# A change to a kernel

A Trainium2 kernel in raw Bass. Each change is traced through the code before it is run; then its result is given, and at the end why.

## The inputs

From the reference program:

~~~python
kernel_name = 'mk_gnn_preln_d4_gnn_r8_5c6352'
~~~

The reference program's inputs, by name, type and shape:

~~~text
x: float32 [3750, 256]
src: int32 [63750]
dst: int32 [63750]
edge_attr_64: float32 [63750, 64]
edge_type_8: int32 [63750]
L0_gnn_conv_weights: float32 [8, 4, 256, 64]
L0_gnn_attn_l: float32 [8, 4, 64]
L0_gnn_attn_r: float32 [8, 4, 64]
L0_gnn_h_bias: float32 [256]
L1_gnn_W: float32 [256, 10]
L1_gnn_bias: float32 [10]
L1_gnn_cluster_emb: float32 [10, 256]
L2_gnn_eps: float32 []
L2_gnn_ee_w1: float32 [64, 256]
L2_gnn_ee_b1: float32 [256]
L2_gnn_ee_w2: float32 [256, 256]
L2_gnn_ee_b2: float32 [256]
L2_gnn_w1: float32 [256, 1024]
L2_gnn_b1: float32 [1024]
L2_gnn_g1: float32 [1024]
L2_gnn_be1: float32 [1024]
L2_gnn_w2: float32 [1024, 1024]
L2_gnn_b2: float32 [1024]
L2_gnn_g2: float32 [1024]
L2_gnn_be2: float32 [1024]
L2_gnn_w3: float32 [1024, 256]
L2_gnn_b3: float32 [256]
L2_gnn_bn_g: float32 [256]
L2_gnn_bn_b: float32 [256]
L3_gnn_gamma: float32 [256]
L3_gnn_beta: float32 [256]
L3_gnn_W_l: float32 [256, 256]
L3_gnn_b_l: float32 [256]
L3_gnn_W_r: float32 [256, 256]
~~~

## The kernel

This version passes the check below. Parts that the changes do not touch are left out, as marked.

~~~python
from contextlib import ExitStack
import concourse.bass as bass
from concourse import mybir
P = 128
F32 = mybir.dt.float32
BF16 = mybir.dt.bfloat16
I32 = mybir.dt.int32
ALU = mybir.AluOpType
ACT = mybir.ActivationFunctionType
AX = mybir.AxisListType.X
DVE = mybir.EngineType.DVE
PE = mybir.EngineType.PE
# ... lines 13 to 26 left out
def gnn(nc, x, src, dst, edge_attr, edge_type, conv_w, attn_l, attn_r, h_bias, gcn_w, gcn_b, cluster,
        eps, ee_w1, ee_b1, ee_w2, ee_b2, w1, b1, g1, be1, w2, b2, g2, be2, w3, b3, bn_g, bn_b,
        gamma, beta, w_l, b_l, w_r, out):
    N, D = x.shape
    E = src.shape[0]
    R, H, _, DH = conv_w.shape
# ... lines 33 to 35 left out
    ED = edge_attr.shape[1]
# ... lines 37 to 42 left out
    T = LB * LT
# ... lines 44 to 59 left out
    NE = T // 4
    K3 = 3 * K
    GR = 167
    a_d = nc.dram_tensor("a_d", (NPAD, AD), BF16).ap()
    rel_d = nc.dram_tensor("rel_d", (T * P,), BF16).ap()
    key_d = nc.dram_tensor("key_d", (T * P,), F32).ap()
    xb_d = nc.dram_tensor("xb_d", (NPAD, D), F32).ap()
    with ExitStack() as ctx:
        def sb(name, shape, dt=F32):
            return ctx.enter_context(nc.sbuf_tensor(name, shape, dt))
        def sem(name):
            return ctx.enter_context(nc.semaphore(name))
        PS = ctx.enter_context(nc.psum_tensor("PS", [P, 8, 512], F32))
        X = sb("X", [P, NT, D])
        SUMS = sb("SUMS", [P, 5, AW])
        SL = sb("SL", [P, 10, D])
        OHB = sb("OHB", [P, 1280])
        AL = sb("AL", [P, 2048])
        BG = sb("BG", [P, 15872])
        DREL = sb("DREL", [P, T + 5])
        IDXST = sb("IDXST", [P, T], I32)
        IDXS = sb("IDXS", [P, T], I32)
        BASE = sb("BASE", [1, T], I32)
        VAL = sb("VAL", [P, T], BF16)
        IDENT = sb("IDENT", [P, P])
        IOTA = sb("IOTA", [P, P])
        IOTP = sb("IOTP", [P, 2])
        EPSC = sb("EPSC", [P, 1])
        W1A = sb("W1A", [ED + 1, D])
        EW2 = sb("EW2", [P, 2, D])
        GW = sb("GW", [P, 2, K])
        CE = sb("CE", [K, D])
        CW = sb("CW", [P, K])
        GB = sb("GB", [P, K])
        STAT = sb("STAT", [P, 2, 12])
        XST = sb("XST", [P, NT, 6])
        MV = sb("MV", [P, NT, 2])
        RS = sb("RS", [P, NT])
        NBI = sb("NBI", [P, NT])
        DG = sb("DG", [P, NT])
        COL = sb("COL", [P, 16])
        COL8 = sb("COL8", [P, 4, KH])
        SM = sb("SM", [P, 2, 8])
        YM = sb("YM", [P, 2, 8])
        QC = sb("QC", [LT, 4, LB])
        QI = sb("QI", [LT, 2, LB], I32)
        ONES = sb("ONES", [P, P])
        ACC, HS = SUMS[:, 0:3, :], SUMS[:, 3:5, :]
        AG = SUMS[:, 1:3, :]
        DEG = SUMS[:, 0, :]
        B2C, B1C, CSUM, CB2, SC2 = COL[:, 0:2], COL[:, 2:4], COL[:, 4:6], COL[:, 6:8], COL[:, 8:9]
        ACF = ACC.rearrange("p a n -> p (a n)")
        HSF = HS.rearrange("p a n -> p (a n)")
        XF = X[:, :, :].rearrange("p t n -> p (t n)")
        SLF = SL[:, :, :].rearrange("p a n -> p (a n)")
        WALL = ACF[:, 0:4096].rearrange("p (c n) -> p c n", c=2)
        ATT = ACF[:, 4096:8192].rearrange("p (i n) -> p i n", i=2)
        STAGE = ACF[:, 4096:4096 + 2 * R * RW].rearrange("p (i r n) -> p i r n", i=2, r=R)
        D80 = ACF[0:HB_, 8256:8256 + NS * P].bitcast(I32).rearrange("p (b e) -> p b e", e=P)
        TF, STF = (HSF[0:LT, 5280 + 512 * i:5792 + 512 * i] for i in range(2))
        RELQ = HSF[0:LT, 6304:6560].bitcast(BF16)
        KFR, KBR, JNR = (HSF[0:1, 5280 + 264 * i:5544 + 264 * i].bitcast(BF16)[:, 0:NS * (NB + 1)]
                         .rearrange("o (b k) -> o b k", b=NS) for i in range(3))
        DI, SI, TI = (SLF[0:LT, 512 * i:512 * i + 512].bitcast(I32) for i in range(3))
        DF, SF = (SLF[0:LT, 1536 + 512 * i:2048 + 512 * i] for i in range(2))
        RELF = SLF[0:LT, 0:512]
        TM = HSF[:, 0:T * R].rearrange("p (t r) -> p t r", r=R)
        OHT = HSF[:, 4000:5280].bitcast(BF16).rearrange("p (h q e) -> p h q e", h=2, q=2)
        ELS = HSF[:, 6560:6560 + NT * RH].rearrange("p (t r) -> p t r", r=RH)
        CONT = SLF[0:HB_, 0:1614].bitcast(BF16)[:, 0:NS * (P + 1)].rearrange("p (b e) -> p b e", b=NS)
        HB = SLF[:, 1664:1664 + D]
        EXT = SLF[:, 1920:1920 + 2 * NB * (H + 1)].rearrange("p (i k c) -> p i k c", i=2, k=NB)
        SEL = SLF[0:HB_, 2120:2504].rearrange("p (c n) -> p c n", c=3)
        ET = XF[:, 0:HB_]
        FS, MX, GX = (XF[0:HB_, 128 + P * i:256 + P * i] for i in range(3))
        ARG, EXS = XF[0:HB_, 512:513 + P], XF[0:HB_, 704:705 + P]
        SFR, SBR, KF4, KB4 = (XF[0:1, 896 + 128 * i:896 + 128 * i + H * (NB + 1)] for i in range(4))
        CFB = XF[0:1, 1408:1408 + 2 * HB_].rearrange("o (i n) -> o i n", i=2)
        FOLLOWS, FOLLOWED, JOINS = (XF[0:1, 1600 + 264 * i:1864 + 264 * i].bitcast(BF16)[:, 0:NS * (NB + 1)]
                                    .rearrange("o (b k) -> o b k", b=NS) for i in range(3))
        SOFT_TILES = 10
        H3 = 3 * (H + 1)
        EXW = 65
        EXB = [v.bitcast(BF16) for v in (SLF[:, 1664:1839], BG[:, 15600:15775])]
        EXR = XF[:, 7528:7528 + NB * (H + 1)].rearrange("p (k c) -> p k c", k=NB)
        DEN = OHB[:, 0:NT * (H + 1)].rearrange("p (t c) -> p t c", t=NT)
        RDN = OHB[:, 1024:1024 + NT * H].rearrange("p (t h) -> p t h", h=H)
        CT = 3
        SOON = CT * IT
        CB = 20
        LEAD = 85
        NG = 3
        GT = NT // NG
        HOME_LAG = GT + 3
        KEY, MULT = XF[:, 2560:2560 + T], XF[:, 3060:3060 + T]
        KEYT = HSF[0:LT, 6816:7328]
        SAME = XF[:, 3560:3688].bitcast(BF16).rearrange("p (i n) -> p i n", i=2)
        BROW = OHB[0:1, 320:320 + T]
        RING = BG[:, 0:3 * NB * RW].rearrange("p (i k n) -> p i k n", i=3, k=NB)
        HT = BG[:, 0:2 * NPAD].rearrange("p (c n) -> p c n", c=2)
        SA = BG[:, 2 * NPAD:15872]
        RB = [v.bitcast(BF16).rearrange("p (h e) -> p h e", h=2) for v in (SA[:, 6144:6784], SA[:, 7296:7936])]
        QR = SA[0:1, 6784:6784 + T].bitcast(I32)
        TMP = OHB[:, 0:10 * RH].rearrange("p (h n) -> p h n", h=2)
        ER = SA[:, 2048:2048 + NT * RH]
        ERB = SA[:, 3200:3200 + (NT + 1) * 3 * RH // 2].bitcast(BF16)
        AW_ = SA[:, 3072:3200].rearrange("p (c n) -> p c n", c=2)
        JR, WR, KR, LR = (BG[0:1, 512 * i:512 * i + T + 1] for i in range(4))
        HTR = BG[:, 15360:15872].rearrange("p (i c n) -> p i c n", i=2, c=2)
        HT1 = BG[:, 0:NT * D].rearrange("p (i c n) -> p i c n", i=NT, c=2)
        CSR = AL[:, D:2 * D].rearrange("p (c n) -> p c n", c=2)
        OH = OHB[:, :].rearrange("p (k n) -> p k n", k=10)
        OHBF = OHB[:, :].bitcast(BF16).rearrange("p (k n two) -> p k n two", k=10, two=2)
        EA = [XF[:, 3688 + 256 * i:3944 + 256 * i].rearrange("p (k n) -> p k n", k=4) for i in range(3)]
        EAT = [XF[0:ED + 1, 4456 + 512 * i:4968 + 512 * i].rearrange("p (k n) -> p k n", k=4) for i in range(2)]
        HM = [XF[:, 5480 + 1024 * i:6504 + 1024 * i].rearrange("p (k n) -> p k n", k=4) for i in range(2)]
        FIRST = BG[0:LT, 3584:3584 + LB * NPAD // 2].bitcast(BF16).rearrange("p (b n) -> p b n", b=LB)
        OWN, OWNR = (BG[0:LT, 11264 + LB * K * i:11264 + LB * K * (i + 1)].rearrange("p (b k) -> p b k", b=LB)
                     for i in range(2))
        OWN3 = BG[0:LT, 11344:11344 + LB * K3 // 2].bitcast(BF16).rearrange("p (b a k) -> p b a k", b=LB, a=3)
        TILE0 = BG[0:LT, 11404:11404 + NT]
        ZOWN = BG[:, 11464:11464 + NT * K].rearrange("p (t k) -> p t k", k=K)
        YS = BG[:, 12300:12300 + NT * K3 // 2].bitcast(BF16).rearrange("p (t a k) -> p t a k", a=3, k=K)
        Y = BG[:, 12800:12800 + NT * K].rearrange("p (t k) -> p t k", k=K)
        Z = BG[:, 13100:13100 + NT * K].rearrange("p (t k) -> p t k", k=K)
        ZM = BG[:, 13400:13400 + NT]
        W1S = BG[:, 0:2048].rearrange("p (c n) -> p c n", c=2)
        BR = [BG[:, 2048:3072], BG[:, 3072:4096]]
        B3R, GNR, BNR = (BG[:, 4096 + D * i:4096 + D * (i + 1)] for i in range(3))
        W2S = BG[:, 4864:13056].rearrange("p (c n) -> p c n", c=KH)
        W3S = BG[:, 13056:15104].rearrange("p (c n) -> p c n", c=KH)
        STRS = [SLF[0:K, 0:20 * P], BG[0:K, 10240:10240 + 10 * P]]
        ZR = AL[:, :].rearrange("p (i n) -> p i n", i=2)
        H1T = SLF[:, 0:2048].rearrange("p (i c n) -> p i c n", i=2, c=KH)
        HIN = OHB[:, 0:512].rearrange("p (i c n) -> p i c n", i=2, c=2)
        H2R = OHB[:, 512:1024].rearrange("p (i n) -> p i n", i=2)
        WRAW = AG[:, 1, 0:1024].rearrange("p (w o n) -> p w o n", w=2, o=2)
        WLR = AG[:, 1, 1024:2048].rearrange("p (w c n) -> p w c n", w=2, c=2)
        BLR = AG[:, 1, 2048:2304]
        GMR, BTR = BG[:, 15104:15360], OHB[:, 1024:1280]
        HR = SLF[:, 2048:2560].rearrange("p (i n) -> p i n", i=2)
        PART = [HS[:, 0, 0:NPAD].bitcast(BF16), HS[:, 1, 0:NPAD].bitcast(BF16), AG[:, 0, 0:NPAD].bitcast(BF16)]
        ZRO = SA[:, 0:AD // 4].bitcast(BF16)
        KEY0, TCOL, MULT0 = SA[:, 1088:1088 + T], SA[:, 4688:4688 + T], SA[:, 5188:5188 + T]
        KEYR = SLF[:, 0:2 * CT * P].rearrange("p (i k n) -> p i k n", i=2, k=CT)
        SAME0 = SLF[:, 2 * CT * P:5 * CT * P // 2].bitcast(BF16).rearrange("p (k n) -> p k n", k=CT)
        IDENTB = IOTA[:, 0:P // 2].bitcast(BF16)
        SG = BG[:, 0:2 * NPAD].rearrange("p (c n) -> p c n", c=2)
        VB = OHB[:, 0:1024].rearrange("p (c n) -> p c n", c=2)
        VBK = OHB[0:K3, 0:512]
        REST = OHB[:, :].rearrange("p (t n) -> p t n", t=5)
        SPLIT3 = BG[:, 2048:13568].bitcast(BF16).rearrange("p (t a n) -> p t a n", t=NT, a=3)
        def slots(*places):
            return [v[:, o:o + 512].bitcast(BF16) for v, o in places]
        AR = [slots(*((BG, 512 * k) for k in range(7))),
              slots(*((AL, 512 * k) for k in range(4)), *((BG, 13568 + 512 * k) for k in range(3))),
              slots(*((SUMS[:, 2, :], 2304 + 512 * k) for k in range(2)), *((AL, 512 * k) for k in range(4)),
                    (SUMS[:, 2, :], 3328))]
        NR = 7
        GROUPS = [(1024 * g, min(1024, 512 + N - 1024 * g)) for g in range(-(-AD // 1024))]
        S = {}
        def s(name):
            if name not in S:
                S[name] = sem(name)
            return S[name]
        PSF = PS[:, :, :].rearrange("p a n -> p (a n)")
        SUM_AT = [PSF[:, 1024 * i + P:1024 * i + 6 * P] for i in range(3)]
        KEY_AT = [PSF[:, 1024 * i:1024 * i + P] for i in range(3)]
        a_set = [sem(f"a_set{k}") for k in range(4)]
        rows_in = [sem(f"rows_in{k}") for k in range(3)]
        PE_MARKS = {n: i + 1 for i, n in enumerate((
            "cw_ps", "base_ps", "f0_den", "n1_ps", "own_tp", "f1_tp", "w3_ps"))}
        DVE_MARKS = {n: i + 1 for i, n in enumerate((
            "relq_ready", "prep_ready", "aw_ready", "er_parts", "base_row", "er_all",
            "gat_start", "edge_start", "loop_done", "dg_in", "y_ready", "own_ready", "z_shift",
            "z_soft"))}
        PS_E = PS[0:HB_, 7, 0:P]
        PS_FIRST, PS_LAST = (PS[0:1, 7, 256 + i * H * (NB + 1):256 + (i + 1) * H * (NB + 1)] for i in range(2))
        PS_EX = PS[:, 7, 424:424 + HB_]
        PS_RESC = PS[:, 7, 504:507]
        PS_CARRY = PS[0:HB_, 7, 508:510]
        EDGE_TURN, EDGE_HIDDEN = PS[:, 6, 0:2 * P], PS[:, 6, :]
        PS_DEN = PS[:, 2, 0:NT * H3]
        PS_SUMS1 = [PS[:, i, 0:D] for i in range(2)]
        PS_ROW1 = [PS[:, 3 + i, 0:D] for i in range(2)]
        PS_LOGIT = PS[:, 5, 0:NT * K]
        PS_CB2 = PS[:, 6, 0:2]
        def adj(p, g, t):
            return (p * len(GROUPS) + g) * NT + t
        def adjacency_here(eng, p, g, t):
            n = adj(p, g, t)
            eng.wait_ge(s(f"a_in{n % NR}"), 16 * (n // NR + 1))
            return AR[p][n % NR]
        def mine(eng, ins, name, value):
            ins.then_inc(s(name), 1)
            eng.wait_ge(s(name), value)
        def pairs(eng, step=None, per=0):
            assert NJ % 3 == 0
            first = step.n if step else 0
            with eng.Fori(0, NJ // 3) as w:
                for b in range(3):
                    if step:
                        step.enter(3 * w + b, per)
                    yield 3 * w + b
                    if step:
                        assert step.n - first == per
                        step.n = first
            if step:
                step.n, step.u = first + NJ * per, None
        def counted_at(n):
            b, k = n // NB, n % NB
            c = SOON + CB * b + k * CB // NB
            new = (k + 1) * CB // NB > k * CB // NB
            return c if new and c < T else None
        def ring(t):
            return SL[:, t % 10, :]
        def bc(ap, shape):
            return ap.broadcast_to(shape)
        def rows(d, t):
            return d[bass.ds(t * P, P), :]
        block = ctx.enter_context(nc.Block())
        @block.sync
        def _(sp):
            def load(dst_ap, src_ap, name):
                sp.dma_start(dst_ap, src_ap).then_inc(s(name), 16)
            def row(ap, n):
                return ap.partition_broadcast(n)
            sp.wait_ge(s("edge_pads"), 4)
            for a, t in ((dst, DI), (src, SI), (edge_type, TI)):
                v = t.rearrange("t (b e) -> t b e", b=LB)
                load(v[:, 0:LB - 1, :], a[0:(LB - 1) * LT * P].rearrange("(b t e) -> t b e", b=LB - 1, e=P), "edges_in")
                n = EFULL - (LB - 1) * LT
                load(v[0:n, LB - 1, :], a[(LB - 1) * LT * P:EFULL * P].rearrange("(t e) -> t e", e=P), "edges_in")
                load(v[n:n + 1, LB - 1, 0:ETAIL], a[EFULL * P:E].rearrange("(o e) -> o e", o=1), "edges_in")
            for h in range(H):
                nb = (NS - 1) * NB
                k = EFULL - nb
                load(D80[h * NB:(h + 1) * NB, 0:NS - 1, :], dst[0:nb * P].rearrange("(b t e) -> t b e", b=NS - 1, e=P), "dst_in")
                load(D80[h * NB:h * NB + k, NS - 1, :], dst[nb * P:EFULL * P].rearrange("(t e) -> t e", e=P), "dst_in")
                load(D80[h * NB + k:h * NB + k + 1, NS - 1, 0:ETAIL], dst[EFULL * P:E].rearrange("(o e) -> o e", o=1),
                     "dst_in")
            load(X[:, 0:NT - 1, :], x[0:(NT - 1) * P, :].rearrange("(t p) d -> p t d", p=P), "x_in")
            sp.wait_ge(s("x_tail_zero"), 1)
            load(X[0:NTAIL, NT - 1, :], x[(NT - 1) * P:N, :], "x_in")
            for c in range(2):
                load(WALL[:, c, :].rearrange("p (r d) -> p r d", r=RH),
                     conv_w.rearrange("r h i d -> i (r h) d")[c * P:(c + 1) * P], "conv_in")
            load(ATT[:, 0, :], row(attn_l.rearrange("r h d -> (r h d)"), P), "conv_in")
            load(ATT[:, 1, :], row(attn_r.rearrange("r h d -> (r h d)"), P), "conv_in")
            with nc.allow_non_contiguous_dma(reason="small weight columns"):
                load(W1A[0:ED, :], ee_w1, "small_in")
                load(W1A[ED:ED + 1, :], ee_b1.rearrange("(o n) -> o n", o=1), "small_in")
                load(EW2[:, :, :], ee_w2.rearrange("(c p) n -> p c n", p=P), "small_in")
                load(GW[:, :, :], gcn_w.rearrange("(c p) n -> p c n", p=P), "small_in")
                load(CE[:, :], cluster, "small_in")
                load(GB[:, :], row(gcn_b, P), "small_in")
                load(B2C, ee_b2.rearrange("(c p) -> p c", p=P), "small_in")
                load(B1C, ee_b1.rearrange("(c p) -> p c", p=P), "small_in")
                load(SC2, eps.partition_broadcast(P), "small_in")
                for c in range(2):
                    load(ZR[:, 0, c * K:(c + 1) * K], cluster.rearrange("k (c p) -> c p k", p=P)[c], "small_in")
# ... lines 321 to 340 left out
            for v in range(NE):
# ... lines 342 to 397 left out
            for j in pairs(sp):
                for i in range(2):
                    sp.wait_ge(s(f"h2r_free{i}"), j + 1)
                    load(H2R[:, i, :], rows(h2_d, 2 * j + i), f"h2r_in{i}")
            for w, a in ((0, w_l), (1, w_r)):
                load(WRAW[:, w, :, :], a.rearrange("(o p) n -> p o n", p=P), "l3_in")
            load(BLR, row(b_l, P), "l3_in")
            assert {adj(2, 0, t) % NR for t in range(3)} == {0, 1, NR - 1}
            adjacency_from(2, 0, 3)
            for i in range(2):
                sp.wait_ge(s(f"m_y{i}"), NJ)
            adjacency_from(2, 3, every)
            for q in range(NT // 5):
                sp.wait_ge(s("o_ready"), 5 * q + 5)
                n = 5 if q < NT // 5 - 1 else 4
                load(out[5 * q * P:(5 * q + n) * P, :].rearrange("(t p) d -> p t d", p=P), X[:, 5 * q:5 * q + n, :], "out")
            load(out[(NT - 1) * P:N, :], X[0:NTAIL, NT - 1, :], "out")
            sp.wait_ge(s("out"), 16 * (NT // 5 + 1))
            for i in range(2):
                sp.wait_ge(s(f"stage_out{i}"), 16 * NJ)
        @block.gpsimd
        def _(pool):
            step = Steps(pool, s("pool_steps"))
            step(pool.memset(IDENT[:, :], 0.0))
            pool.affine_select(out=IDENT[:, :], in_=IDENT[:, :], compare_op=ALU.not_equal, fill=1.0, base=0,
                               pattern=[[-1, P]], channel_multiplier=1).then_inc(s("const_ready"), 1)
            pool.iota(IOTA[:, :], pattern=[[1, P]], base=0, channel_multiplier=0,
                      allow_small_or_imprecise_dtypes=True).then_inc(s("const_ready"), 1)
            pool.iota(IOTP[:, :], pattern=[[P, 2]], base=0, channel_multiplier=1,
                      allow_small_or_imprecise_dtypes=True).then_inc(s("const_ready"), 1)
            step(pool.memset(ZRO, 0.0))
            pool.iota(TCOL, pattern=[[1, T]], base=0, channel_multiplier=0,
                      allow_small_or_imprecise_dtypes=True).then_inc(s("zero_ready"), 1)
            pool.wait_ge(s("norm_scale"), 1)
            for t in range(NT):
                pool.dma_start(rows(a_d, t).rearrange("p (a n) -> p a n", a=2),
                               bc(ZRO.unsqueeze(1), [P, 2, AD // 2])).then_inc(s("a_zero"), 16)
            pool.wait_ge(s("n0_tp"), NT)
            step(pool.memset(SEL, 0.0))
            for a in range(3):
                step(pool.affine_select(out=SEL[:, 0, :], in_=SEL[:, 0, :], compare_op=ALU.not_equal, fill=1.0,
                                        base=NB * (a * (H + 1) + 1), pattern=[[-NB, P]], channel_multiplier=1))
            for c in range(2):
                v = SEL[:, 1 + c, :].rearrange("p (h n) -> p h n", h=2)
                step(pool.affine_select(out=v, in_=v, compare_op=ALU.not_equal, fill=1.0, base=-2 * NB * c,
                                        pattern=[[-NB, 2], [0, DH]], channel_multiplier=1))
            pool.memset(EXT, 1.0).then_inc(s("sel_ready"), 1)
            def scatter(t):
                pool.indirect_dma_start(
                    a_d.rearrange("n (w o) -> (n w) o", o=1), bass.IndirectOffsetOnAxis(ap=IDXS[:, t:t + 1], axis=0),
                    VAL[:, t:t + 1], None,
                ).then_inc(a_set[t % 4], 16)
            def gather(t):
                if t >= 3 * NB:
                    pool.wait_ge(s("agg_ps"), t - 3 * NB + 1 + 20)
                pool.indirect_dma_start(
                    RING[:, t // NB % 3, t % NB, :], None, feat_d.rearrange("n (r d) -> (n r) d", r=R),
                    bass.IndirectOffsetOnAxis(ap=IDXST[:, t:t + 1], axis=0),
                ).then_inc(rows_in[t // NB % 3], 16)
            pool.wait_ge(s("x_biased"), 1)
            pool.dma_start(xb_d.rearrange("(t p) d -> p t d", p=P), X[:, :, :]).then_inc(s("x_out"), 16)
            pool.wait_ge(s("a_zero"), 16 * NT)
            for t in range(SOON):
                if t % CT == 0:
                    pool.wait_ge(s("val_ready"), t // CT + 3)
                scatter(t)
            pool.wait_ge(s("dve_mark"), DVE_MARKS["er_all"])
            pool.wait_ge(s("idx_ready"), 2)
            for i in range(2):
                pool.wait_ge(s(f"stage_out{i}"), 16 * NJ)
            def scatter_late(n):
                if (n - SOON) % CB == 0:
                    pool.wait_ge(s("val_batch"), (n - SOON) // CB + 1)
                scatter(n)
            counted = SOON
            for t in range(T):
                gather(t)
                if t >= LEAD and (t - LEAD + 1) * 1 // 2 > (t - LEAD) * 1 // 2:
                    scatter_late(counted)
                    counted += 1
            for i, n in enumerate(range(counted, TR)):
                pool.wait_ge(s("agg_ps"), 20 + min(T - 3 * NB + 2 + i, T))
                scatter_late(n)
            pool.wait_ge(s("l3_d"), 7 * (NJ - 1) + 1)
            pool.memset(SG, 0.0).then_inc(s("acc_zero"), 1)
        @block.scalar
        def _(act):
            step = Steps(act, s("act_steps"))
            def rstd(l):
                act.wait_ge(s("norm_stats"), l + 1)
                act.activation(RS[:, :], MV[:, :, 1], ACT.Sqrt, bias=EPSC[:, 0:1]).then_inc(s("norm_sqrt"), 1)
                act.wait_ge(s("norm_scale"), l + 1)
            def norm_row(l, t):
                act.activation(ring(t), X[:, t, :], ACT.Relu, scale=RS[:, t:t + 1],
                               bias=NBI[:, t:t + 1]).then_inc(s(f"n{l}_hr"), 1)
            rstd(0)
            for t in range(NT):
                if t >= 10:
                    act.wait_ge(s("n0_tp"), t - 9)
                norm_row(0, t)
            act.wait_ge(s("small_in"), 16 * 15)
            act.activation(B1C, B1C, ACT.Relu).then_inc(s("b1_relu"), 1)
            act.wait_ge(s("elr_done"), 2 * 4)
            for t in range(NT):
                i = t % 2
                if t >= 2:
                    act.wait_ge(s(f"stage_out{i}"), 16 * (t // 2))
                act.activation(STAGE[:, i, :, D:RW], ELS[:, t, :].rearrange("p (r h) -> p r h", r=R),
                               ACT.Copy).then_inc(s("tab_el"), 1)
                for q in range(4):
                    act.wait_ge(s("tab_ps"), 4 * t + q + 1)
                    act.activation(STAGE[:, i, 2 * q:2 * q + 2, 0:D], PS[:, 4 + q, :].rearrange("p (r n) -> p r n", r=2),
                                   ACT.Copy).then_inc(s("tab_free"), 1)
                act.wait_ge(s("tab_free"), 4 * t + 8)
                act.wait_ge(s("tab_el"), t + 1)
                act.dma_start(rows(feat_d, t), STAGE[:, i, :, :].rearrange("p r n -> p (r n)")).then_inc(s(f"stage_out{i}"), 16)
            for i in range(2):
                act.wait_ge(s(f"stage_out{i}"), 16 * NJ)
            act.wait_ge(s("cont_ready"), 1)
            act.activation(SUMS[:, :, :].rearrange("p a n -> p (a n)"), bc(EPSC[:, 0:1], [P, 5 * AW]), ACT.Copy,
                           scale=0.0).then_inc(s("acc_zero"), 1)
            def soft_exp(b):
                act.wait_ge(s("e_shift"), b + 1)
                act.activation(EXS, ARG, ACT.Exp).then_inc(s("e_exp"), 1)
            def soft_take(b):
                act.wait_ge(s("ex_ps"), b + 1)
                act.activation(EXT[:, b % 2, :, 1:H + 1].rearrange("p k h -> p h k"),
                               PS_EX.rearrange("p (h k) -> p h k", h=H), ACT.Copy).then_inc(s("ex_sb"), 1)
            def edge_turned(v):
                act.wait_ge(s("ea_used"), v + 1)
                if v >= 2:
                    act.wait_ge(s("hid_ps"), 2 * (v - 1))
                turned = EDGE_TURN.rearrange("p (k n) -> p k n", k=2)
                act.activation(EAT[v % 2][0:ED, 0::2, :], turned[0:ED, :, :], ACT.Copy).then_inc(s("ea_t"), 1)
                act.activation(EAT[v % 2][0:ED, 1::2, :], turned[ED:2 * ED, :, :], ACT.Copy).then_inc(s("ea_t"), 1)
            def edge_relu(v, q):
                act.wait_ge(s("hid_ps"), 2 * v + q + 1)
                if v >= 2 and q == 0:
                    act.wait_ge(s("agg_ps"), 20 + 4 * (v - 1))
                act.activation(HM[v % 2][:, 2 * q:2 * q + 2, :], EDGE_HIDDEN.rearrange("p (k n) -> p k n", k=2),
                               ACT.Relu).then_inc(s("hid_ready"), 1)
            act.wait_ge(s("sel_ready"), 1)
            act.wait_ge(s("x_out"), 16)
            edge_turned(0)
            edge_turned(1)
            for q in range(2):
                edge_relu(0, q)
            soft_exp(0)
            soft_take(0)
            for b in range(NS):
                act.wait_ge(s("ex_sb"), b + 1)
                for k in range(NB):
                    v = (NB * b + k) // 4
                    if b + 1 < NS and k == 12:
                        soft_exp(b + 1)
                    for q in range(H):
                        m = RING[:, b % 3, k, q * DH:(q + 1) * DH]
                        last = act.activation(m, m, ACT.Copy, scale=EXT[:, b % 2, k, 1 + q:2 + q])
                    last.then_inc(s("msg_ready"), 1)
                    if k % 4 == 0 and v >= 1:
                        edge_relu(v, 1)
                    if k % 4 == 2 and v + 1 < NE:
                        edge_relu(v + 1, 0)
                    if k % 4 == 3 and v + 2 < NE:
                        edge_turned(v + 2)
                    if b + 1 < NS and k == 16:
                        soft_take(b + 1)
            def row_in(t):
                act.wait_ge(s("n1_tp"), t + 1)
                act.activation(HT1[:, t, :, :], PS_ROW1[t % 2].rearrange("p (c n) -> p c n", c=2),
                               ACT.Copy).then_inc(s("n1_ht"), 1)
            act.wait_ge(s("dve_mark"), DVE_MARKS["dg_in"])
            act.activation(DG[:, :], DG[:, :], ACT.Sqrt, bias=1.0).then_inc(s("dg_sqrt"), 1)
            for g in range(NG):
                v = slice(GT * g, GT * (g + 1))
                act.wait_ge(s("norm_stats"), g + 2)
                act.activation(RS[:, v], MV[:, v, 1], ACT.Sqrt, bias=EPSC[:, 0:1]).then_inc(s("norm_sqrt"), 1)
                act.wait_ge(s("norm_scale"), g + 2)
                for t in range(GT * g, GT * (g + 1)):
                    if t >= 10:
                        act.wait_ge(s("n1_used"), t - 9)
                        act.wait_ge(s("n1_tp"), t - 9)
                    norm_row(1, t)
                    if t >= GT * g + 2:
                        row_in(t - 2)
                for t in range(GT * (g + 1) - 2, GT * (g + 1)):
                    row_in(t)
            for c in range(8):
                act.wait_ge(s("deg_ps"), c + 1)
                n = min(512, AW - 512 * c)
                act.activation(DEG[:, 512 * c:512 * c + n], PS[:, 4 + c % 4, 0:n], ACT.Copy).then_inc(s("deg_sb"), 1)
            act.wait_ge(s("dve_mark"), DVE_MARKS["z_shift"])
            act.activation(Z, Z, ACT.Exp).then_inc(s("z_exp"), 1)
            act.wait_ge(s("dve_mark"), DVE_MARKS["z_soft"])
            for q in range(-(-NT // 4)):
                n = min(4, NT - 4 * q)
                act.wait_ge(s("g1_tp"), q + 1)
                act.activation(STRS[q // 5][:, (q % 5) * 4 * P:((q % 5) * 4 + n) * P], PS[0:K, q % 4, 0:n * P],
                               ACT.Copy).then_inc(s("g1_st"), 1)
            def split_cast(out, in_, name, n):
                act.wait_ge(s(name), n)
                act.activation(out, in_, ACT.Copy).then_inc(s("split"), 1)
            rstd(NG + 1)
            for q in range(NT // 5):
                v = slice(5 * q, 5 * q + 5)
                for t in range(5 * q, 5 * q + 5):
                    if t >= 10:
                        act.wait_ge(s("n2_tp"), t - 9)
                        if t % 5 == 0:
                            act.wait_ge(s(f"h2_out{q % 2}"), 16 * (q // 2))
                            act.wait_ge(s("rest"), 2 * (q - 2) + 1)
                    norm_row(2, t)
                k = 5 * q % 10
                split_cast(SPLIT3[:, v, 0, :], SL[:, k:k + 5, :], "n2_hr", 5 * q + 5)
                for part in (1, 2):
                    split_cast(SPLIT3[:, v, part, :], REST, "rest", 2 * q + part)
            def hidden_norm(i, j, l):
                n = 2 * j + l + 1
                act.wait_ge(s(f"m_var{i}"), n)
                act.activation(SM[:, i, 2:3], SM[:, i, 1:2], ACT.Sqrt, bias=EPSC[:, 0:1]).then_inc(s(f"m_sqrt{i}"), 1)
# ... lines 618 to 695 left out
        def _(pe):
            def turn(out_ap, in_ap, k):
                return pe.transpose(out_ap, in_ap, IDENT[0:k, 0:k])
            pe.sem_inc(s("agg_ps"), 20)
# ... lines 700 to 725 left out
                    pe.wait_ge(s("n0_ht"), v + 1)
                    for c in range(2):
                        last = pe.matmul(PS[:, 4 + v // 8, (v % 8) * 2 * RH:(v % 8 + 1) * 2 * RH],
                                         HT[:, c, v * P:(v + 1) * P], AW_[:, c, :], start=(c == 0), stop=(c == 1))
                    if v % 8 == 7 or v == NT - 1:
                        last.then_inc(s("elr_ps"), 1)
            pe.wait_ge(s("elr_done"), 2 * 4)
            for c in range(2):
                last = pe.matmul(PS[:, 6, 0:K], CSR[:, c, :], GW[:, c, :], start=(c == 0), stop=(c == 1))
            last.then_inc(s("pe_mark"), 1)
            def table_part(t, q):
                pe.wait_ge(s("tab_free"), 4 * t + q + 1)
                for c in range(2):
                    last = pe.matmul(PS[:, 4 + q, :], HT[:, c, t * P:(t + 1) * P], WALL[:, c, q * 512:(q + 1) * 512],
                                     start=(c == 0), stop=(c == 1))
                last.then_inc(s("tab_ps"), 1)
            def er_half(u, h, qs):
                pe.wait_ge(s("oht_ready"), 2 * u + h + 5)
                pe.wait_ge(s("er_done"), 2 * u + h + 1)
                for k in range(5):
                    o = PS[:, h, k * 3 * RH:(k + 1) * 3 * RH]
                    q = qs[5 * h + k]
                    pe.matmul(o, OHT[:, h, 0, k * P:(k + 1) * P], ERB[:, bass.ds(q, 3 * RH)], start=True, stop=False)
                    last = pe.matmul(o, OHT[:, h, 1, k * P:(k + 1) * P], ERB[:, bass.ds(q + 3 * RH, 3 * RH)],
                                     start=False, stop=True)
                last.then_inc(s("er_ps"), 1)
            pe.wait_ge(s("dve_mark"), DVE_MARKS["base_row"])
            pe.matmul(PS[:, 3, 0:T], ONES[0:1, :], BROW, start=True, stop=True).then_inc(s("pe_mark"), 1)
            halves = 0
            for n in range(4 * NT):
                table_part(n // 4, n % 4)
                if halves * 4 * NT <= n * 2 * IT:
                    u, h = halves // 2, halves % 2
                    if h == 0:
                        _, qs = nc.values_load_multi_w_load_instructions(
                            QR[:, 10 * u:10 * u + 10], engines=[PE], min_val=0, max_val=(NT - 1) * 3 * RH,
                            skip_runtime_bounds_check_because="clamped to the last node tile when it was computed")
                    er_half(u, h, qs)
                    halves += 1
            assert halves == 2 * IT
            def soft_turn(b):
                pe.wait_ge(s("e_in"), b + 1)
                turn(PS_E, ET, P).then_inc(s("e_ps"), 1)
            def soft_ends(b):
                pe.wait_ge(s("m_local"), b + 1)
                ident = IDENT[0:HB_, 0:HB_].rearrange("p (h k) -> p h k", h=H)
                pe.matmul(PS_FIRST.rearrange("o (h k) -> o h k", h=H)[:, :, 0:NB], MX[:, 0:1], ident, is_transpose=True,
                          start=True, stop=True)
                pe.matmul(PS_LAST.rearrange("o (h k) -> o h k", h=H)[:, :, 1:NB + 1], MX[:, P - 1:P], ident,
                          is_transpose=True, start=True, stop=True).then_inc(s("ends_ps"), 1)
            def soft_carry(b):
                pe.wait_ge(s("carry"), b + 1)
                for i in range(2):
                    last = turn(PS_CARRY[:, i:i + 1], CFB[:, i, :], 1)
                last.then_inc(s("carry_ps"), 1)
            def soft_back(b):
                pe.wait_ge(s("e_exp"), b + 1)
                turn(PS_EX, EXS[:, 0:P], HB_)
                pe.matmul(PS_RESC[:, 0:1], SEL[:, 0, :], EXS[:, P:P + 1], start=True, stop=False)
                pe.matmul(PS_RESC[:, 0:1], IDENT[0:1, :], ONES[0:1, 0:1], start=False, stop=True)
                for c in range(1, 3):
                    last = pe.matmul(PS_RESC[:, c:c + 1], SEL[:, c, :], EXS[:, P:P + 1], start=True, stop=True)
                last.then_inc(s("ex_ps"), 1)
            def gat_sum(b, k):
                n = NB * b + k
                at = SUM_AT[n % 3]
                c = counted_at(n)
                if c is not None:
                    turn(KEY_AT[n % 3], bc(KEY[:, c:c + 1], [P, P]), P)
                if k == 0:
                    pe.wait_ge(s("ex_split"), b + 1)
                pe.wait_ge(s("msg_ready"), n + 1)
                pe.matmul(at[0:EXW, 0:P], EXB[b % 2][:, k * H3:k * H3 + EXW], OHBF[:, k % 10, :, 1], start=True, stop=True)
                for c in range(2):
                    last = pe.matmul(at[:, (c + 1) * P:(c + 2) * P], RING[:, b % 3, k, c * P:(c + 1) * P],
                                     OH[:, k % 10, :], start=True, stop=True)
                last.then_inc(s("agg_ps"), 1)
            pe.wait_ge(s("sel_ready"), 1)
            def net_turn(v):
                pe.wait_ge(s(f"ea_in{v % 3}"), 16 * (v // 3 + 1) + (16 if v == NE - 1 else 0))
                if v == 1:
                    pe.wait_ge(s("ea_t"), 2)
                if v >= 2:
                    pe.wait_ge(s("hid_ready"), 2 * (v - 1) + 1)
                for k in range(2):
                    last = turn(EDGE_TURN[:, k * P:(k + 1) * P],
                                EA[v % 3][:, 2 * k:2 * k + 2, :].rearrange("p k f -> p (k f)"), P)
                last.then_inc(s("ea_used"), 1)
            def hidden(v, q):
                if v == 0 or q == 1:
                    pe.wait_ge(s("ea_t"), 2 * min(v + 2, NE))
                if v + q >= 1:
                    pe.wait_ge(s("hid_ready"), 2 * v + q)
                for k in range(2):
                    last = pe.matmul(EDGE_HIDDEN[:, k * D:(k + 1) * D], EAT[v % 2][:, 2 * q + k, :], W1A[:, :],
                                     start=True, stop=True)
                last.then_inc(s("hid_ps"), 1)
            def hidden_sum(n):
                v, k = n // 4, n % 4
                if n % 5 == 0:
                    pe.wait_ge(s("oh_ready"), n // 5 + 1)
                if k % 2 == 0:
                    pe.wait_ge(s("hid_ready"), 2 * v + k // 2 + 1)
                pe.wait_ge(s("added"), n + 8)
                for c in range(2):
                    pe.matmul(SUM_AT[n % 3][:, (3 + c) * P:(4 + c) * P], HM[v % 2][:, k, c * P:(c + 1) * P],
                              OH[:, n % 10, :], start=True, stop=True)
            pe.wait_ge(s("dve_mark"), DVE_MARKS["edge_start"])
            net_turn(0)
            net_turn(1)
            for q in range(2):
                hidden(0, q)
            for part in (soft_turn, soft_ends, soft_carry, soft_back):
                part(0)
            def adjacent(p, g, t, lhs):
                w = GROUPS[g][1]
                if t == 0 and g >= 2:
                    pe.wait_ge(s("d_free"), p * len(GROUPS) + g - 1)
                rhs = adjacency_here(pe, p, g, t)
                for part in range(3):
                    for c in range(2):
                        for o in range(0, w, 512):
                            m = min(512, w - o)
                            last = pe.matmul(PS[:, 4 * (g % 2) + 2 * c + o // 512, 0:m], lhs(t, part)[:, c * P:(c + 1) * P],
                                             rhs[:, o:o + m], start=(t == 0 and part == 0),
                                             stop=(t == NT - 1 and part == 2))
                last.then_inc(s("a_used"), 1)
            SOFT_PE = {4: soft_turn, 7: soft_ends, 10: soft_carry, 14: soft_back}
            for b in range(NS):
                for k in range(NB):
                    n = NB * b + k
                    if b + 1 < NS and k in SOFT_PE:
                        SOFT_PE[k](b + 1)
                    hidden_sum(n)
                    gat_sum(b, k)
                    if k % 4 == 1 and n // 4 + 2 < NE:
                        net_turn(n // 4 + 2)
                    if k % 2 == 0 and n // 4 + 1 < NE:
                        hidden(n // 4 + 1, k % 4 // 2)
            def weight_sums():
                pe.wait_ge(s("added"), T + 10)
                for t in range(NT):
                    last = turn(PS_DEN[:, H3 * t:H3 * (t + 1)], SUMS[0:H3, 0, t * P:(t + 1) * P], H3)
                last.then_inc(s("pe_mark"), 1)
            def sums_turn(t):
                if t >= 2:
                    pe.wait_ge(s("f0_done"), t - 1)
                for c in range(2):
                    last = turn(PS_SUMS1[t % 2][:, c * P:(c + 1) * P], SUMS[:, c + 1, t * P:(t + 1) * P], P)
                last.then_inc(s("f0_tp"), 1)
            def row_turn(t):
                pe.wait_ge(s("n1_hr"), t + 1)
                if t >= 2:
                    pe.wait_ge(s("n1_ht"), t - 1)
                for c in range(2):
                    last = turn(PS_ROW1[t % 2][:, c * P:(c + 1) * P], ring(t)[:, c * P:(c + 1) * P], P)
                last.then_inc(s("n1_tp"), 1)
            def row_logits(t):
                pe.wait_ge(s("n1_ht"), t + 1)
                for c in range(2):
                    last = pe.matmul(PS_LOGIT[:, t * K:(t + 1) * K], HT1[:, t, c, :], GW[:, c, :],
                                     start=(c == 0), stop=(c == 1))
                return last
            weight_sums()
            pe.wait_ge(s("b1_relu"), 1)
            for f in range(2):
                for c in range(2):
                    pe.matmul(PS_CB2[:, f:f + 1], EW2[:, c, f * P:(f + 1) * P], B1C[:, c:c + 1],
                              start=(c == 0), stop=(c == 1))
            for i in range(NT + HOME_LAG + 2):
                if i < NT:
                    sums_turn(i)
                if 0 <= i - HOME_LAG < NT:
                    row_turn(i - HOME_LAG)
                if 0 <= i - HOME_LAG - 2 < NT:
# ... lines 901 to 1087 left out
        def _(dve):
# ... lines 1089 to 1252 left out
            for i in range(2):
                step(dve.memset(EAT[i][ED:ED + 1, :, :], 1.0))
# ... lines 1255 to 1260 left out
            for i in range(3):
                step(dve.memset(SUM_AT[i][:, 0:P], 0.0))
# ... lines 1263 to 1315 left out
            dve.sem_inc(s("added"), 10)
            SOFT_DVE = {2: soft_in, 4: soft_local, 7: soft_rows, 10: soft_shift, 18: soft_split}
            for b in range(NS):
# ... lines 1319 to 1321 left out
                for k in range(NB):
# ... lines 1323 to 1337 left out
                    add = tt(a, a, SUM_AT[n % 3].rearrange("p (a n) -> p a n", a=5), ALU.add)
# ... lines 1339 to 1342 left out
                    else:
                        ts(SAME[:, n % 2, :], KEY_AT[n % 3], KEY[:, c:c + 1], 0.0, ALU.is_equal, ALU.add,
# ... lines 1345 to 1664 left out
~~~

## The check

Each version is built for the chip and then run in the instruction-level simulator with its race detector on. The run must end, and the outputs must be finite and agree with the reference within bounds. A version can fail by a data race, a semaphore race, a deadlock, NaN or inf, wrong values, a read of memory that it has not written, or a refusal by the build. The simulator fills memory that was never written with NaN and refuses most reads of bytes that still belong to an earlier tile.

## Change 1, to the kernel above

~~~diff
--- before.py
+++ after.py
@@ -223,8 +223,8 @@
                 S[name] = sem(name)
             return S[name]
         PSF = PS[:, :, :].rearrange("p a n -> p (a n)")
-        SUM_AT = [PSF[:, 1024 * i + P:1024 * i + 6 * P] for i in range(3)]
-        KEY_AT = [PSF[:, 1024 * i:1024 * i + P] for i in range(3)]
+        SUM_AT = [PSF[:, 5 * P * i:5 * P * (i + 1)] for i in range(3)]
+        KEY_AT = [PSF[:, P * (15 + i):P * (16 + i)] for i in range(3)]
         a_set = [sem(f"a_set{k}") for k in range(4)]
         rows_in = [sem(f"rows_in{k}") for k in range(3)]
         PE_MARKS = {n: i + 1 for i, n in enumerate((
@@ -238,7 +238,8 @@
         PS_EX = PS[:, 7, 424:424 + HB_]
         PS_RESC = PS[:, 7, 504:507]
         PS_CARRY = PS[0:HB_, 7, 508:510]
-        EDGE_TURN, EDGE_HIDDEN = PS[:, 6, 0:2 * P], PS[:, 6, :]
+        EDGE_TURN = PSF[:, 18 * P:20 * P]
+        EDGE_HIDDEN = [PS[:, 5 + q, :] for q in range(2)]
         PS_DEN = PS[:, 2, 0:NT * H3]
         PS_SUMS1 = [PS[:, i, 0:D] for i in range(2)]
         PS_ROW1 = [PS[:, 3 + i, 0:D] for i in range(2)]
@@ -534,7 +535,7 @@
                 act.wait_ge(s("hid_ps"), 2 * v + q + 1)
                 if v >= 2 and q == 0:
                     act.wait_ge(s("agg_ps"), 20 + 4 * (v - 1))
-                act.activation(HM[v % 2][:, 2 * q:2 * q + 2, :], EDGE_HIDDEN.rearrange("p (k n) -> p k n", k=2),
+                act.activation(HM[v % 2][:, 2 * q:2 * q + 2, :], EDGE_HIDDEN[q].rearrange("p (k n) -> p k n", k=2),
                                ACT.Relu).then_inc(s("hid_ready"), 1)
             act.wait_ge(s("sel_ready"), 1)
             act.wait_ge(s("x_out"), 16)
@@ -803,21 +804,19 @@
             pe.wait_ge(s("sel_ready"), 1)
             def net_turn(v):
                 pe.wait_ge(s(f"ea_in{v % 3}"), 16 * (v // 3 + 1) + (16 if v == NE - 1 else 0))
-                if v == 1:
-                    pe.wait_ge(s("ea_t"), 2)
-                if v >= 2:
-                    pe.wait_ge(s("hid_ready"), 2 * (v - 1) + 1)
+                if v >= 1:
+                    pe.wait_ge(s("ea_t"), 2 * v)
                 for k in range(2):
                     last = turn(EDGE_TURN[:, k * P:(k + 1) * P],
                                 EA[v % 3][:, 2 * k:2 * k + 2, :].rearrange("p k f -> p (k f)"), P)
                 last.then_inc(s("ea_used"), 1)
             def hidden(v, q):
-                if v == 0 or q == 1:
-                    pe.wait_ge(s("ea_t"), 2 * min(v + 2, NE))
-                if v + q >= 1:
-                    pe.wait_ge(s("hid_ready"), 2 * v + q)
+                if q == 0:
+                    pe.wait_ge(s("ea_t"), 2 * (v + 1))
+                if v >= 1:
+                    pe.wait_ge(s("hid_ready"), 2 * (v - 1) + q + 1)
                 for k in range(2):
-                    last = pe.matmul(EDGE_HIDDEN[:, k * D:(k + 1) * D], EAT[v % 2][:, 2 * q + k, :], W1A[:, :],
+                    last = pe.matmul(EDGE_HIDDEN[q][:, k * D:(k + 1) * D], EAT[v % 2][:, 2 * q + k, :], W1A[:, :],
                                      start=True, stop=True)
                 last.then_inc(s("hid_ps"), 1)
             def hidden_sum(n):
~~~

### Trace

1. The diff, hunk by hunk.
 - `SUM_AT[i]` moves from `1024*i+128 .. 1024*i+768` to `640*i .. 640*(i+1)`. `KEY_AT[i]` moves from `1024*i` to `128*(15+i)`.
 - `EDGE_TURN` moves from bank 6 to columns 2304..2560. `EDGE_HIDDEN` becomes two whole banks, 5 and 6.
 - ACT `edge_relu` reads `EDGE_HIDDEN[q]`.
 - PE `net_turn` waits on `ea_t` instead of `hid_ready`. `hidden` gets new `ea_t` and `hid_ready` thresholds and writes `EDGE_HIDDEN[q]`.

2. The map in 512-column banks.
 - Old slots: slot 0 in banks 0 and 1, slot 1 in banks 2 and 3, slot 2 in banks 4 and 5, each with its key in the same banks. Edge work had bank 6 and softmax bank 7.
 - New sums: slot 0 is 0..640 (banks 0, 1), slot 1 is 640..1280 (banks 1, 2), slot 2 is 1280..1920 (banks 2, 3).
 - New keys: 1920..2048 (bank 3), 2048..2176 and 2176..2304 (bank 4). `EDGE_TURN` is bank 4, columns 256..512.
 - No bytes overlap, and bank 7 is untouched.

3. Does one matmul output cross a bank? Every sum output is one 128-column block starting at a multiple of 128, so none straddles 512, 1024 or 1536. The two `EDGE_TURN` blocks start at 2304 and 2432, inside bank 4. Each `hidden` output is 256 columns in one bank. All are legal.

4. Do the `start=True` flags spoil a neighbour? `first_mm` clears bits over the bank, not data. Every matmul into banks 0 to 6 in this loop is a single `start=True, stop=True` or a transpose. The one chain here, `PS_RESC[:, 0:1]`, lives in bank 7, which the edit leaves alone. No partial sum is lost.

5. The rows that the matmul leaves unwritten: `at[0:EXW, 0:P]` covers 65 partitions, and the DVE zeroes the rest by `step(dve.memset(SUM_AT[i][:, 0:P], 0.0))`. That uses the name, so it follows to 0..128, 640..768 and 1280..1408. The full-slot add thus reads initialized rows. The lines just around the memset are left out.

6. Do the new edge waits deadlock?
 - Prologue: `net_turn(0)` raises `ea_used` to 1; `edge_turned(0)` brings `ea_t` to 2; `net_turn(1)` waits for 2 and passes. `hidden(0,0)` waits for `ea_t` 2, and neither half waits on `hid_ready`.
 - Middle trip, v = 5: PE at k%4==1 calls `net_turn(7)`, waiting `ea_t` 12... the formula is `2 * v` = 14, reached after `edge_turned(6)`, which ACT issues at k%4==3 of v = 4. `hidden(6,0)` also waits for 14. Its `hid_ready` bound is 2*5+1 = 11, from `edge_relu(5,0)`, issued at k%4==2 of v = 4. `hidden(6,1)` waits for 12, from `edge_relu(5,1)` at k%4==0 of v = 5, before PE needs it at k%4==2.
 - Last: `hidden(NE-1,0)` waits `2*NE`, the maximum count. Every producer precedes its consumer.

7. Are the edge buffers still protected byte for byte? `net_turn(v)` overwrites `EDGE_TURN` after `ea_t >= 2v`, when both ACT reads of v-1 have finished. `hidden(v,q)` overwrites bank 5+q after `hid_ready >= 2*(v-1)+q+1`, when the same half of v-1 has been read. `EAT[v % 2]` is rewritten only after `hid_ps >= 2*(v-1)`, so `hidden(v-2,1)` has finished. The removed waits lose no byte ordering.

8. Earlier users of the banks: `table_part` last writes banks 4 to 7, and ACT evacuates them in q order. The old edge area used bank 6, q=2; the new areas in banks 4 and 5 use q=0 and 1, evacuated earlier on the same in-order ACT queue. `edge_start`'s own lines are left out, but whatever covers bank 6's copy covers these. After the loop, `weight_sums` waits `added >= T + 10`, which orders PE after the last sum add. Nothing new appears there.

9. Can PE write a bank while DVE reads it? PE has `pe.wait_ge(s("added"), n + 8)` and the count starts at `dve.sem_inc(s("added"), 10)`.
 - n = 0: bound 8; n = 1: 9; n = 2: 10. All pass on the initial 10, with no add done.
 - n = 3: bound 11, so one add is done. In general only the adds through n-3 are known complete, which protects slot n%3 alone.
 - The DVE add of trip 0 reads all of `SUM_AT[0]`, including 512..640 in bank 1. PE at n = 1 runs `gat_sum`, whose outputs are 640..768, 768..896 and 896..1024, all in bank 1, partitions 0..127.
 - Its other waits are `ex_split` (k == 0 only) and `msg_ready >= 2`, which come from the softmax work and ACT's row scaling. Neither says that add 0 is done.

10. Might some indirect path order them? `hidden_sum(1)` adds `hid_ready`, `added` 9 and, on multiples of 5, `oh_ready`. ACT's `msg_ready` for n = 1 follows ACT's scaling of row 1, and ACT waits on no add for it. The printed waits therefore leave add 0 and `gat_sum(1)` unordered. The same holds later: at n = 100, slot 1, bound 108 means 98 adds, through n = 97; add 99 of slot 0 may still read bank 1 while PE writes it.

11. What does the rule say? The Trainium skill's page on PSUM states that two engines on one bank and one 32-partition quadrant at once raise `PSUM_COLLISION`, even with disjoint columns, and that guarding must be by bank, not address. Both accesses cover the same quadrants. The old 1024-column pitch gave adjacent slots disjoint bank pairs, so lagging adds could run beside PE writes.

12. The remaining pairs: slots 1 and 2 share bank 2. `KEY_AT[0]` shares bank 3 with slot 2. In bank 4, ACT reads `EDGE_TURN` while DVE reads `KEY_AT[1]` in `ts(SAME[...], KEY_AT[n % 3], ...)`, and PE turns keys there without waiting on `ea_t`. These are further unordered bank sharings. The separate edge banks 5 and 6 are clean.

13. Weighing: the edge semaphores, shapes and byte lifetimes hold. The packed sums do not hold at bank granularity; the earliest case is `gat_sum(1)` against the add of trip 0 in bank 1, unordered on every schedule and repeated all through the loop. The forecast is a race report for a PSUM bank conflict. The remaining doubt is whether the detector compares banks or only bytes; by bytes alone this version would pass.

Verdict before the run: it fails with a data race (chance of passing: 24 in 100).

### Result

The version failed with a data race.

~~~text
PsumBankConflict: PSUM bank conflict (core 0): DVE READ(PS) and the earlier PE WRITE(PS) both use PSUM bank 1, partitions 0-31, and nothing orders them: the earlier instruction is PE instruction #1427 and engine DVE is only synchronized with PE instructions through #1419.
Prior Instruction I-18442 :  PE Matmult out=[dt.float32@PS_set+896:[[4096, 128], [1, 128]]] in=[dt.float32@OHB_set+128:[[1280, 128], [1, 128]], dt.float32@BG_set+388:[[15872, 128], [1, 128]]] start_tensor_calc=True stop_tensor_calc=True tile_size=(128, 128) tile_position=(0, 0)  update:S[agg_ps]++1
Current Instruction I-30460 : DVE TensorTensor wait:S[added]>=10 out=[dt.float32@SUMS_set:R[DVE_tmp_30463][[19400, 128], [3880, 5], [1, 128]]] in=[dt.float32@SUMS_set:R[DVE_tmp_30463][[19400, 128], [3880, 5], [1, 128]], dt.float32@PS_set:[[4096, 128], [1, 640]]] op=AluOpType.add 
~~~

## Trying a fix

Step 9: PE #1427 is the last matmul of `gat_sum(1)`, at column 896; DVE's add of trip 0 reads columns 0 to 640. Both use bank 1. Repair: two slots with private bank pairs, `added` bound `n + 9`; this also cures step 12's shared banks.

~~~diff
--- before.py
+++ after.py
@@ -224,6 +224,6 @@
             return S[name]
         PSF = PS[:, :, :].rearrange("p a n -> p (a n)")
-        SUM_AT = [PSF[:, 5 * P * i:5 * P * (i + 1)] for i in range(3)]
-        KEY_AT = [PSF[:, P * (15 + i):P * (16 + i)] for i in range(3)]
+        SUM_AT = [PSF[:, 1024 * i + P:1024 * i + 6 * P] for i in range(2)]
+        KEY_AT = [PSF[:, 1024 * i:1024 * i + P] for i in range(2)]
         a_set = [sem(f"a_set{k}") for k in range(4)]
         rows_in = [sem(f"rows_in{k}") for k in range(3)]
@@ -790,8 +790,8 @@
             def gat_sum(b, k):
                 n = NB * b + k
-                at = SUM_AT[n % 3]
+                at = SUM_AT[n % 2]
                 c = counted_at(n)
                 if c is not None:
-                    turn(KEY_AT[n % 3], bc(KEY[:, c:c + 1], [P, P]), P)
+                    turn(KEY_AT[n % 2], bc(KEY[:, c:c + 1], [P, P]), P)
                 if k == 0:
                     pe.wait_ge(s("ex_split"), b + 1)
@@ -826,7 +826,7 @@
                 if k % 2 == 0:
                     pe.wait_ge(s("hid_ready"), 2 * v + k // 2 + 1)
-                pe.wait_ge(s("added"), n + 8)
+                pe.wait_ge(s("added"), n + 9)
                 for c in range(2):
-                    pe.matmul(SUM_AT[n % 3][:, (3 + c) * P:(4 + c) * P], HM[v % 2][:, k, c * P:(c + 1) * P],
+                    pe.matmul(SUM_AT[n % 2][:, (3 + c) * P:(4 + c) * P], HM[v % 2][:, k, c * P:(c + 1) * P],
                               OH[:, n % 10, :], start=True, stop=True)
             pe.wait_ge(s("dve_mark"), DVE_MARKS["edge_start"])
@@ -1258,5 +1258,5 @@
             dve.wait_ge(s("cont_ready"), 1)
             dve.wait_ge(s("tab_free"), 4 * NT + 4)
-            for i in range(3):
+            for i in range(2):
                 step(dve.memset(SUM_AT[i][:, 0:P], 0.0))
             step(dve.memset(PS[0:1, 7, 256:256 + 2 * H * (NB + 1)], -BIG))
@@ -1335,5 +1335,5 @@
                     dve.wait_ge(s("agg_ps"), n + 21)
                     a = SUMS[:, :, bass.ds(base[k], P)]
-                    add = tt(a, a, SUM_AT[n % 3].rearrange("p (a n) -> p a n", a=5), ALU.add)
+                    add = tt(a, a, SUM_AT[n % 2].rearrange("p (a n) -> p a n", a=5), ALU.add)
                     add._wait_ge(s("added"), n + 10)
                     c = counted_at(n)
@@ -1341,5 +1341,5 @@
                         add.then_inc(s("added"), 1)
                     else:
-                        ts(SAME[:, n % 2, :], KEY_AT[n % 3], KEY[:, c:c + 1], 0.0, ALU.is_equal, ALU.add,
+                        ts(SAME[:, n % 2, :], KEY_AT[n % 2], KEY[:, c:c + 1], 0.0, ALU.is_equal, ALU.add,
                            accum_out=MULT[:, c:c + 1]).then_inc(s("added"), 1)
                     if k % 10 == 6 and n // 5 + 1 < T // 5:
~~~

Slots take banks 0-1 and 2-3, the edge turn bank 4, the hidden halves 5 and 6, softmax 7. The bound `n + 9` means that trip `n-2` is finished before its slot is rewritten, while trip `n-1` reads the other pair. New risks: a left-out DVE line that needs PE further ahead would deadlock, a left-out three-slot use would break, and the key read must likely precede the `added` increment. The printed dependencies support the shorter distance. Chance of passing: 82 in 100.

The patched version passed the check.

The run confirms that two slots with private bank pairs and `n + 9` order every sum access; it was not run on a chip. The patch cures the fault, step 12's sharings included. It keeps the two hidden banks and the separate turn area, but gives up the third slot and one trip of PE's lead over the adds. That the key read precedes the `added` increment need not be guessed: the patch's context prints the `ts` that reads `KEY_AT` with `.then_inc(s("added"), 1)`, so that instruction itself gives the increment. The fear of a left-out DVE line or a left-out three-slot use did rest on lines not printed, and only the run answers it.

## Why change 1 failed

The deciding rule is the one in the message and in the Trainium skill's PSUM page: guard by bank and quadrant, not by address. Before the change the same `n + 8` wait was enough, because the 1024-column pitch gave each slot its own two banks. A chip can be hit too, when the two accesses overlap in time: the page gives `PSUM_COLLISION` and wrong reads for a TensorE write against a VectorE read.

The trace in hindsight. The forecast was right. Step 9 decided it, and step 11 supplied the bank rule.

Step 6: "waiting `ea_t` 12" is false and corrected in its own sentence to 14. Step 9: outputs "all in bank 1, partitions 0..127" is false for 640..768, which `at[0:EXW, 0:P]` limits to partitions 0..64; the other two outputs do cover 0..127. Its list of the outputs of `gat_sum` also leaves out the key turn, which goes to `KEY_AT[n % 3]` whenever `counted_at(n)` gives a column, at n = 1 to `KEY_AT[1]` in bank 4. Step 10: that `hidden_sum(1)` adds `hid_ready` is false, since that wait stands under `if k % 2 == 0` and k is 1 there; its only wait is `added >= 9`, and the step's conclusion stands.

The result settles step 13's doubt: the detector compares banks, since columns 896..1024 and 0..640 do not overlap. Step 8 rested on the left-out `edge_start` lines; the patched version keeps the edge areas in banks 4, 5 and 6 and passed. The sharings of step 12 were never reported on their own, because the patched version removes them together with the reported one.

To carry over. When PSUM slots of a pipeline are repacked, list the banks of each slot and check that the semaphores order every two accesses by different engines to slots sharing a bank and quadrant, two reads included, and not only reuse of the same slot.
